# Full and causal attention with residuals, each followed by an expert mixture

A Trainium2 kernel in raw Bass, and a series of changes to it. Each change is traced through the code, then its result is given.

The kernel runs a projection, an attention, a residual add and an expert mixture twice, first without and then with the causal mask, and each phase is a `Block` in which semaphores order the engines. In `attention`, GpSimd builds bf16 split stacks of Q and K for eight quads of four heads, and TensorE turns them into `kt`, `qt_max` and `qt` through two alternating PSUM buffers `unit`, which VectorE empties. Per slot TensorE writes scores into three `score` banks, ScalarE takes the exponential into `probs`, and TensorE accumulates the weighted values in `weighted`. The 38 preparation jobs of the next quad and two `y` jobs for finished halves are threaded between the slots. `unit_filled` and `unit_done` count these jobs, and each fill from the third on waits for the job two before it to be emptied.

## The inputs

The reference program's inputs, by name, type and shape:

~~~text
L0_attn_a_x: float32 [2, 1024, 128]
L0_attn_a_ln_g: float32 [128]
L0_attn_a_ln_b: float32 [128]
L0_attn_a_Wq: float32 [128, 128]
L0_attn_a_bq: float32 [128]
L0_attn_a_Wk: float32 [128, 128]
L0_attn_a_bk: float32 [128]
L0_attn_a_Wv: float32 [128, 128]
L0_attn_a_bv: float32 [128]
L0_attn_b_qkv_kernel: float32 [128, 384]
L0_attn_b_qkv_bias: float32 [1, 384]
L0_ffn_W_up: float32 [64, 1024]
L0_ffn_A_up: float32 [64, 64, 32]
L0_ffn_B_up: float32 [64, 64, 32]
L0_ffn_scale_up: float32 [1]
L0_ffn_bias_up: float32 [4096]
L0_ffn_W_down: float32 [64, 4096]
L0_ffn_A_down: float32 [64, 32, 64]
L0_ffn_B_down: float32 [64, 32, 64]
L0_ffn_scale_down: float32 [1]
L0_ffn_bias_down: float32 [1024]
~~~

## The kernel

This version passes the check below. Parts that the changes do not touch are left out, as marked.

~~~python
from contextlib import ExitStack
import concourse.bass as bass
from concourse import mybir
F32 = mybir.dt.float32
BF16 = mybir.dt.bfloat16
U32 = mybir.dt.uint32
ALU = mybir.AluOpType
ACT = mybir.ActivationFunctionType
AXX = mybir.AxisListType.X
P = 128
BATCH, SEQ, D = 2, 1024, 128
HEADS, HD = 16, 8
TILES = BATCH * SEQ // P
TPB = SEQ // P
QUADS = BATCH * HEADS // 4
EXPERTS = 64
D1, F1 = 32, 64
TOKROWS = D1 * D1 // D
EPS = 1e-5
MASKED = -1e30
BANK = 512
STACK = 64
STACK_USED = 56
class Kernel:
    def __init__(self, nc, a, out):
        self.nc, self.a, self.out = nc, a, out
        self.names = 0
    def sem(self, ctx, name):
        self.names += 1
        return ctx.enter_context(self.nc.semaphore(f"{name}_{self.names}"))
    def sb(self, ctx, name, shape, dt=F32):
        self.names += 1
        return ctx.enter_context(self.nc.sbuf_tensor(f"{name}_{self.names}", shape, dt))
    def banks(self, ctx, n=8):
        self.names += 1
        return [ctx.enter_context(self.nc.psum_tensor(f"bank{i}_{self.names}", [P, BANK], F32)) for i in range(n)]
    def setup(self, ctx):
# ... lines 38 to 59 left out
        with ExitStack() as c:
# ... lines 61 to 68 left out
            JOBS = 1 + F1 // 8 + 1
            @block.sync
            def _(sp):
                sp.dma_start(self.x[:], a["L0_attn_a_x"].rearrange("b (t p) d -> p (b t) d", p=P)).then_inc(x_in, 16)
                sp.dma_start(wu[:], a["L0_ffn_W_up"]).then_inc(loaded, 16)
                sp.dma_start(wd[:], a["L0_ffn_W_down"]).then_inc(loaded, 16)
                sp.dma_start(bu[:], a["L0_ffn_bias_up"].rearrange("(o p) -> o p", p=F1)).then_inc(loaded, 16)
                sp.dma_start(bd[:], a["L0_ffn_bias_down"].rearrange("(o p) -> o p", p=D1)).then_inc(loaded, 16)
                for n, k in enumerate(("Wq", "Wk", "Wv")):
                    sp.dma_start(self.w_qkv[:, n * D:(n + 1) * D], a["L0_attn_a_" + k]).then_inc(x_in, 16)
                sp.dma_start(self.w_qkv_b[:], a["L0_attn_b_qkv_kernel"]).then_inc(x_in, 16)
                for k in ("A_up", "B_up", "A_down", "B_down"):
                    sp.dma_start(self.tab[k][:], a["L0_ffn_" + k].rearrange("e o i -> e (o i)")).then_inc(x_in, 16)
                sp.wait_ge(x_in, 9 * 16)
            @block.scalar
            def _(act):
                for n, k in enumerate(("bq", "bk", "bv")):
                    act.dma_start(self.b_qkv[:, n * D:(n + 1) * D],
                                  a["L0_attn_a_" + k].partition_broadcast(P)).then_inc(const, 16)
                act.dma_start(self.b_qkv_b[:], a["L0_attn_b_qkv_bias"][0].partition_broadcast(P)).then_inc(const, 16)
                act.dma_start(self.ln_g[:], a["L0_attn_a_ln_g"].rearrange("(p o) -> p o", o=1)).then_inc(const, 16)
                act.dma_start(self.ln_b[:], a["L0_attn_a_ln_b"].rearrange("(p o) -> p o", o=1)).then_inc(const, 16)
                act.dma_start(self.scale_up[:], a["L0_ffn_scale_up"].partition_broadcast(P)).then_inc(const, 16)
                act.dma_start(self.scale_dn[:], a["L0_ffn_scale_down"].partition_broadcast(P)).then_inc(const, 16)
                act.wait_ge(const, 8 * 16)
            @block.gpsimd
            def _(pool):
                nc.gpsimd.memset(self.ident[:], 0.0).then_inc(chain, 1)
                nc.gpsimd.memset(self.identb[:], 0.0).then_inc(chain, 1)
                nc.gpsimd.memset(self.mask_qk[:], 0.0).then_inc(chain, 1)
                nc.gpsimd.memset(self.mask_kq[:], 0.0).then_inc(chain, 1)
                nc.gpsimd.memset(self.half_neg[:], -0.5).then_inc(chain, 1)
                nc.gpsimd.iota(self.iota_e[:], pattern=[[1, EXPERTS]], base=0, channel_multiplier=0,
                               allow_small_or_imprecise_dtypes=True).then_inc(chain, 1)
                pool.wait_ge(chain, 6)
                for m in (self.ident, self.identb):
                    nc.gpsimd.affine_select(out=m[:], in_=m[:], pattern=[[-1, P]], compare_op=ALU.not_equal,
                                            fill=1.0, base=0, channel_multiplier=1).then_inc(chain, 1)
                nc.gpsimd.affine_select(out=self.mask_qk[:], in_=self.mask_qk[:], pattern=[[-1, P]],
                                        compare_op=ALU.is_ge, fill=MASKED, base=0,
                                        channel_multiplier=1).then_inc(chain, 1)
                nc.gpsimd.affine_select(out=self.mask_kq[:], in_=self.mask_kq[:], pattern=[[1, P]],
                                        compare_op=ALU.is_ge, fill=MASKED, base=0,
                                        channel_multiplier=-1).then_inc(chain, 1)
            @block.tensor
            def _(pe):
                pe.wait_ge(chain, 10)
                pe.wait_ge(loaded, 4 * 16)
                for r in range(TOKROWS):
                    last = nc.tensor.transpose(bank[0][:, r * 64:(r + 1) * 64], wu[:, r * D:(r + 1) * D],
                                               self.ident[0:64, 0:64])
                last.then_inc(filled, 1)
                for j in range(F1 // 8):
                    if j == 7:
                        pe.wait_ge(evacuated, 1)
                    for o in range(8):
                        for half in range(2):
                            last = nc.tensor.matmul(bank[(1 + j) % 8][64 * half:64 * half + 64, o * 64:(o + 1) * 64],
                                                    wd[:, (8 * j + o) * 64:(8 * j + o + 1) * 64],
                                                    self.ident[0:64, 0:64], start=True, stop=True)
                    last.then_inc(filled, 1)
                pe.wait_ge(evacuated, 2)
                for half in range(2):
                    nc.tensor.matmul(bank[1][64 * half:64 * half + 64, 0:F1], bu[:], self.ident[0:64, 0:64],
                                     start=True, stop=True)
                for g in range(4):
                    last = nc.tensor.matmul(bank[1][32 * g:32 * g + 32, F1:F1 + D1], bd[:], self.ident[0:32, 0:32],
                                            start=True, stop=True)
                last.then_inc(filled, 1)
            @block.vector
            def _(dve):
                for j in range(JOBS):
                    dve.wait_ge(filled, j + 1)
                    b = bank[j % 8]
                    if j == 0:
                        nc.vector.tensor_copy(self.router_up[:].rearrange("p r e -> p (r e)"), b[:]).then_inc(evacuated, 1)
                    elif j < JOBS - 1:
                        nc.vector.tensor_copy(self.router_dn[:, 8 * (j - 1):8 * j, :].rearrange("p o e -> p (o e)"),
                                              b[:]).then_inc(evacuated, 1)
                    else:
                        nc.vector.tensor_copy(self.bias_up[:], b[:, 0:F1]).then_inc(evacuated, 1)
                        nc.vector.tensor_copy(self.bias_dn[:], b[:, F1:F1 + D1]).then_inc(evacuated, 1)
    def layernorm_dve(self, dve, src, dst, s, tag):
# ... lines 152 to 158 left out
        for t in range(TILES):
            nc.vector.tensor_scalar(dst[:, t, :], src[:, t, :], s["meanvar"][:, t, 0:1], s["rstd"][:, t:t + 1],
                                    ALU.subtract, ALU.mult).then_inc(s["normed"], 1)
    def layernorm_pool(self, pool, s, tag):
        nc = self.nc
        pool.wait_ge(s["stat_done"], (2 * tag + 2) * TILES)
        nc.gpsimd.tensor_scalar(s["rstd"][:], s["meanvar"][:, :, 1], EPS, None, ALU.add).then_inc(s["rstd_done"], 1)
        pool.wait_ge(s["rstd_done"], 2 * tag + 1)
        nc.gpsimd.tensor_tensor(s["rstd"][:], s["rstd"][:], self.half_neg[:], ALU.pow).then_inc(s["rstd_done"], 1)
    def layernorm_state(self, c):
# ... lines 169 to 173 left out
    def project(self, causal, qkv):
        nc = self.nc
        with ExitStack() as c:
# ... lines 177 to 187 left out
            TJ = TILES // 4
            @block.tensor
            def _(pe):
                for j in range(TJ):
                    for t in range(4 * j, 4 * j + 4):
                        pe.wait_ge(s["normed"], (norms - 1) * TILES + t + 1)
                        last = nc.tensor.transpose(bank[j][:, (t % 4) * P:(t % 4 + 1) * P], xn[:, t, :], self.ident[:])
                    last.then_inc(filled, 1)
                for t in range(TILES):
                    if t % 4 == 0:
                        pe.wait_ge(by_act, t // 4 + 1)
                    if t >= 4:
                        pe.wait_ge(by_dve, t - 3)
                    nc.tensor.matmul(bank[4 + t % 4][:, 0:3 * D], xt[:, t, :], w[:], start=True,
                                     stop=True).then_inc(filled, 1)
            @block.scalar
            def _(act):
                for j in range(TJ):
                    act.wait_ge(filled, j + 1)
                    dst = xt[:, 4 * j:4 * j + 4, :].rearrange("p t r -> p (t r)")
                    if causal:
                        nc.scalar.activation(dst, bank[j][:], ACT.Identity).then_inc(by_act, 1)
                    else:
                        nc.scalar.activation(dst, bank[j][:], ACT.Identity, bias=self.ln_b[:],
                                             scale=self.ln_g[:]).then_inc(by_act, 1)
            @block.gpsimd
            def _(pool):
                for n in range(norms):
                    self.layernorm_pool(pool, s, n)
            @block.vector
            def _(dve):
                self.layernorm_dve(dve, self.x, xn, s, 0)
                if not causal:
                    dve.wait_ge(s["normed"], TILES)
                    self.layernorm_dve(dve, xn, xn, s, 1)
                for t in range(TILES):
                    dve.wait_ge(filled, TJ + t + 1)
                    src = bank[4 + t % 4][:, 0:3 * D]
                    if causal:
                        nc.vector.tensor_tensor(rows[:, t, :], src, bias[:], ALU.add).then_inc(by_dve, 1)
                    else:
                        b, tt = t // TPB, t % TPB
                        half = qkv[:, 4 * b:4 * b + 4].rearrange("p q (u t h) e -> p (q u) t h e", u=2, h=2)
                        for n in range(3):
                            cut = lambda v: v.rearrange("p (s u h e) -> p s u h e", s=3, h=2, e=HD)[:, n]
                            ins = nc.vector.tensor_tensor(half[:, :, tt, :, n * HD:(n + 1) * HD], cut(src),
                                                          cut(bias[:]), ALU.add)
                        ins.then_inc(by_dve, 1)
            @block.sync
            def _(sp):
                if causal:
                    per = TILES // QUADS
                    by_row = self.scratch_qkv.rearrange("(t p) f -> p t f", p=P)
                    by_pos = self.scratch_qkv.rearrange("r (c f) -> (r c) f", f=24) \
                                             .rearrange("(i n p) f -> p i n f", p=P, i=QUADS)
                    for i in range(QUADS):
                        sp.wait_ge(by_dve, per * (i + 1))
                        sp.dma_start(by_row[:, per * i:per * i + per, :], rows[:, per * i:per * i + per, :]) \
                          .then_inc(stored, 16)
                    for i in range(QUADS):
                        sp.wait_ge(stored, 16 * QUADS)
                        dst = qkv[:, i].rearrange("p (u t h) f -> p u h t f", u=2, h=2)
                        for g in range(4):
                            sp.dma_start(dst[:, g // 2, g % 2], by_pos[:, i, g * TPB:(g + 1) * TPB]).then_inc(back, 16)
                    sp.wait_ge(back, 16 * QUADS * 4)
    def attention(self, causal, qkv, y):
        nc = self.nc
        scale = 1.0 / (2.0 * D) ** 0.5 if causal else 1.0 / HD ** 0.5
        with ExitStack() as c:
            sb, sem = self.sb, self.sem
            q_stack = [sb(c, "q_stack", [P, 2, TPB, 2, STACK], BF16) for _ in range(2)]
            k_stack = [sb(c, "k_stack", [P, 2, TPB, 2, STACK], BF16) for _ in range(2)]
            v_aug = [sb(c, "v_aug", [P, 2, TPB, 2, 32]) for _ in range(2)]
            rest = sb(c, "rest", [P, 4 * TPB, HD])
            kt = [sb(c, "kt", [P, 2, SEQ], BF16) for _ in range(2)]
            qt_max = sb(c, "qt_max", [P, 2, SEQ], BF16)
            qt = [sb(c, "qt", [P, 2, SEQ], BF16) for _ in range(2)]
            mx = sb(c, "mx", [P, 2, TPB, 2])
            NP = 8
            probs = sb(c, "probs", [P, NP, BANK])
            ysum = sb(c, "ysum", [P, BANK])
            yrec = sb(c, "yrec", [P, 2, 4, 4])
            self.names += 1
            unit = [c.enter_context(nc.psum_tensor(f"unit{u}_{self.names}", [P, 2 * BANK], F32)) for u in range(2)]
            score = [c.enter_context(nc.psum_tensor(f"score{u}_{self.names}", [P, BANK], F32)) for u in range(3)]
            weighted = c.enter_context(nc.psum_tensor(f"weighted_{self.names}", [P, BANK], F32))
            blank, link, k_built, q_built, v_built = (sem(c, n) for n in ("blank", "link", "k_built", "q_built", "v_built"))
            unit_filled, unit_done = sem(c, "unit_filled"), sem(c, "unit_done")
            shift_link, shift_ready = sem(c, "shift_link"), sem(c, "shift_ready")
            scores_ready, probs_ready, probs_used = (sem(c, n) for n in ("scores_ready", "probs_ready", "probs_used"))
            sum_copied, norm_link = sem(c, "sum_copied"), sem(c, "norm_link")
            stored = sem(c, "stored")
            block = c.enter_context(nc.Block())
            SLOTS = [(qh, kb, max(0, kb * P - qh * BANK) if causal else 0) for qh in range(2) for kb in range(TPB)
                     if not causal or kb * P < (qh + 1) * BANK]
            NS = len(SLOTS)
            UNITS = 4 * NS
            HALF0 = sum(qh == 0 for qh, _, _ in SLOTS)
            diag = lambda qh, kb: causal and kb * P >= qh * BANK
            PREP = [("k", 0), ("q", 0), ("k", 1), ("q", 1)]
            PREP += [("max", 0, t, g) for t in range(TPB) for g in range(2)]
            PREP += [("max", 1, t, g) for t in range(2) for g in range(2)]
            PREP += [("shifted", 0)]
            PREP += [("max", 1, t, g) for t in range(2, TPB) for g in range(2)]
            PREP += [("shifted", 1)]
            NPREP = len(PREP)
            JOBS = NPREP + 2
            def step_jobs(first, prep, last):
                by_slot = [[] for _ in range(NS + 1)]
                if not first:
                    by_slot[0].append(("y", 1))
                if prep:
                    for n, job in enumerate(PREP):
                        by_slot[min(NS - 1, n * NS // NPREP)].append(job)
                by_slot[HALF0 + 1].append(("y", 0))
                if last:
                    by_slot[NS].append(("y", 1))
                return by_slot
            def jobs_before(i):
                return NPREP if type(i) is int and i == 0 else JOBS * i + NPREP - 1
            def job_parity(i):
                return NPREP % 2 if type(i) is int and i == 0 else (NPREP - 1) % 2
            assert JOBS % 2 == 0
            def job_number(i, first, prep, last, want):
                n = 0
                for jobs in step_jobs(first, prep, last):
                    for job in jobs:
                        if job == want:
                            return jobs_before(i) + n
                        n += 1
            def same_bank_before(u):
                if u >= 3:
                    return 3
                return next(UNITS - v for v in range(UNITS - 1, -1, -1) if v % 3 == u) + u
            def build(pool, i, par, links):
                n = [0]
                def chained(ins):
                    ins.then_inc(link, 1)
                    n[0] += 1
                    pool.wait_ge(link, links + n[0])
                if i >= 2:
                    pool.wait_ge(unit_filled, JOBS * i - 2 * JOBS + NPREP)
                for stack, off, his, mids, lo in ((k_stack[par], HD, (1, 4, 6), (2, 5), 3),
                                                  (q_stack[par], 0, (1, 2, 3), (4, 5), 6)):
                    src = qkv[:, i, :, off:off + HD]
                    part = lambda k: stack[:, :, :, :, 8 * k:8 * k + 8].rearrange("p u t h e -> p (u t h) e")
                    chained(nc.gpsimd.tensor_copy(part(his[0]), src))
                    for k in his[1:]:
                        nc.gpsimd.tensor_copy(part(k), part(his[0])).then_inc(link, 1)
                        n[0] += 1
                    chained(nc.gpsimd.tensor_tensor(rest[:], src, part(his[0]), ALU.subtract))
                    chained(nc.gpsimd.tensor_copy(part(mids[0]), rest[:]))
                    nc.gpsimd.tensor_copy(part(mids[1]), part(mids[0])).then_inc(link, 1)
                    n[0] += 1
                    chained(nc.gpsimd.tensor_tensor(rest[:], rest[:], part(mids[0]), ALU.subtract))
                    nc.gpsimd.tensor_copy(part(lo), rest[:]).then_inc(k_built if off else q_built, 1)
                    pool.wait_ge(k_built if off else q_built, i + 1)
                if i >= 2:
                    pool.wait_ge(probs_used, UNITS * i - UNITS)
                nc.gpsimd.tensor_copy(v_aug[par][:, :, :, :, 0:HD].rearrange("p u t h e -> p (u t h) e"),
                                      qkv[:, i, :, 2 * HD:3 * HD]) \
                  .then_inc(v_built, 1)
                return n[0]
            @block.gpsimd
            def _(pool):
                for b in range(2):
                    nc.gpsimd.memset(k_stack[b][:], 0.0).then_inc(blank, 1)
                    nc.gpsimd.memset(q_stack[b][:], 0.0).then_inc(blank, 1)
                    nc.gpsimd.memset(v_aug[b][:], 0.0).then_inc(blank, 1)
                pool.wait_ge(blank, 6)
                for b in range(2):
                    nc.gpsimd.memset(k_stack[b][:, :, :, :, 0:2], 1.0).then_inc(blank, 1)
                    nc.gpsimd.memset(v_aug[b][:, :, :, :, HD:HD + 1], 1.0).then_inc(blank, 1)
                pool.wait_ge(blank, 10)
                per = build(pool, 0, 0, 0)
                for i in range(1, QUADS):
                    build(pool, i, i % 2, i * per)
            def scores_of(pe, i, par, slot, first):
                qh, kb, off = SLOTS[slot]
                for g in range(4):
                    u = 4 * slot + g
                    back = same_bank_before(u)
                    if not (first and u < 3):
                        pe.wait_ge(probs_ready, i * UNITS + (u - back + 1))
                    rows = slice(64 * (g % 2), 64 * (g % 2) + STACK_USED)
                    out = score[u % 3]
                    ins = nc.tensor.matmul(out[:, off:BANK], kt[par][rows, g // 2, kb * P:kb * P + P],
                                           qt[par][rows, g // 2, qh * BANK + off:(qh + 1) * BANK],
                                           start=True, stop=not diag(qh, kb))
                    if diag(qh, kb):
                        ins = nc.tensor.matmul(out[:, off:off + P], self.identb[:], self.mask_kq[:],
                                               start=False, stop=True)
                    ins.then_inc(scores_ready, 1)
            def weigh(pe, i, par, slot, first):
                qh, kb, off = SLOTS[slot]
                if slot == 0:
                    pe.wait_ge(v_built, i + 1)
                    if not first:
                        pe.wait_ge(sum_copied, 2 * i)
                if slot == HALF0:
                    pe.wait_ge(sum_copied, 2 * i + 1)
                for g in range(4):
                    u = 4 * slot + g
                    pe.wait_ge(probs_ready, i * UNITS + u + 1)
                    nc.tensor.matmul(weighted[32 * g:32 * g + 32, off:BANK], v_aug[par][:, g // 2, kb, g % 2, :],
                                     probs[:, u % NP, off:BANK], start=kb == 0,
                                     stop=slot in (HALF0 - 1, NS - 1)).then_inc(probs_used, 1)
            def unit_job(pe, job, number, static_number, i_prep, par_prep, i):
                ubuf = unit[static_number % 2]
                if not (type(number) is int and number < 2):
                    pe.wait_ge(unit_done, number - 1)
                kind = job[0]
                if kind in ("k", "q", "shifted"):
                    pair = job[1]
                    if kind == "k":
                        pe.wait_ge(k_built, i_prep + 1)
                        src = k_stack[par_prep]
                    else:
                        src = q_stack[par_prep]
                        if kind == "q":
                            pe.wait_ge(q_built, i_prep + 1)
                        else:
                            pe.wait_ge(shift_ready, 2 * i_prep + pair + 1)
                    dst = ubuf[:].bitcast(BF16)
                    for t in range(TPB):
                        ins = nc.tensor.transpose(dst[:, t * P:(t + 1) * P], src[:, pair, t, :, :].rearrange("p h k -> p (h k)"),
                                                  self.identb[:])
                elif kind == "max":
                    _, pair, t, g = job
                    if t == 0 and g == 0:
                        pe.wait_ge(unit_done, number - max_since[pair])
                    rows = slice(64 * g, 64 * g + STACK_USED)
                    width = (t + 1) * P if causal else SEQ
                    for h in range(0, width, BANK):
                        end = min(h + BANK, width)
                        on_diag = causal and end == width
                        ins = nc.tensor.matmul(ubuf[:, h:end], qt_max[rows, pair, t * P:t * P + P],
                                               kt[par_prep][rows, pair, h:end], start=True, stop=not on_diag)
                        if on_diag:
                            ins = nc.tensor.matmul(ubuf[:, width - P:width], self.identb[:], self.mask_qk[:],
                                                   start=False, stop=True)
                else:
                    half = job[1]
                    pe.wait_ge(sum_copied, 2 * i + half + 1)
                    for t in range(4):
                        ins = nc.tensor.transpose(ubuf[:, t * P:(t + 1) * P], ysum[:, t * P:(t + 1) * P], self.ident[:])
                ins.then_inc(unit_filled, 1)
            max_since = {p: PREP.index(("max", p, 0, 0)) - PREP.index(("q", p)) - 1 for p in range(2)}
            def walk(i, first, prep, last):
                n = 0
                for slot, jobs in enumerate(step_jobs(first, prep, last)):
                    for job in jobs:
                        quad = i + 1
                        if job[0] == "y":
                            quad = i - 1 if job[1] == 1 and slot == 0 else i
                        yield slot, job, jobs_before(i) + n, job_parity(i) + n, quad
                        n += 1
            def pe_step(pe, i, par, first=False, prep=True, last=False):
                jobs = list(walk(i, first, prep, last))
                for slot in range(NS):
                    if slot == 0:
                        pe.wait_ge(unit_done, jobs_before(i))
                    scores_of(pe, i, par, slot, first)
                    for s, job, number, static, quad in jobs:
                        if s == slot:
                            unit_job(pe, job, number, static, quad, 1 - par, quad)
                    if slot:
                        weigh(pe, i, par, slot - 1, first)
                weigh(pe, i, par, NS - 1, first)
                for s, job, number, static, quad in jobs:
                    if s == NS:
                        unit_job(pe, job, number, static, quad, 1 - par, quad)
            def drive(engine, step):
                step(engine, 0, 0, first=True)
                with engine.Fori(1, QUADS - 1, 2) as i:
                    step(engine, i, 1)
                    step(engine, i + 1, 0)
                step(engine, QUADS - 1, 1, prep=False, last=True)
            @block.tensor
            def _(pe):
                pe.wait_ge(blank, 10)
                for n, job in enumerate(PREP):
                    unit_job(pe, job, n, n, 0, 0, 0)
                drive(pe, pe_step)
            def copy_sums(act, i, half, first):
                done = i * UNITS + (UNITS if half else 4 * HALF0)
                act.wait_ge(probs_used, done)
                if not (first and half == 0):
                    act.wait_ge(unit_filled, copied_job(i, half, first) + 1)
                nc.scalar.activation(ysum[:], weighted[:], ACT.Copy).then_inc(sum_copied, 1)
            def copied_job(i, half, first):
                if half == 0:
                    return jobs_before(i)
                flat = [j for jobs in step_jobs(first, True, False) for j in jobs]
                return jobs_before(i) + flat.index(("y", 0))
            def act_step(act, i, par, first=False, prep=True, last=False):
                for slot in range(NS):
                    qh, kb, off = SLOTS[slot]
                    for g in range(4):
                        u = 4 * slot + g
                        act.wait_ge(scores_ready, i * UNITS + u + 1)
                        if not (first and u < NP):
                            act.wait_ge(probs_used, i * UNITS + (u - NP + 1))
                        nc.scalar.activation(probs[:, u % NP, off:BANK], score[u % 3][:, off:BANK], ACT.Exp,
                                             scale=scale).then_inc(probs_ready, 1)
                    if slot == HALF0:
                        copy_sums(act, i, 0, first)
                done = i * UNITS + UNITS
                act.wait_ge(probs_used, done)
                if prep:
                    act.wait_ge(unit_filled, copied_job(i, 1, first) + 1)
                else:
                    act.wait_ge(unit_filled, jobs_before(i) + 2)
                nc.scalar.activation(ysum[:], weighted[:], ACT.Copy).then_inc(sum_copied, 1)
            @block.scalar
            def _(act):
                drive(act, act_step)
            def dve_job(dve, job, number, static_number, par_prep, quad, norms):
                ubuf = unit[static_number % 2]
                dve.wait_ge(unit_filled, number + 1)
                kind = job[0]
                if kind in ("k", "q", "shifted"):
                    pair = job[1]
                    dst = {"k": kt[par_prep], "q": qt_max, "shifted": qt[par_prep]}[kind]
                    nc.vector.tensor_copy(dst[:, pair, :], ubuf[:].bitcast(BF16)[:, 0:SEQ]).then_inc(unit_done, 1)
                elif kind == "max":
                    _, pair, t, g = job
                    width = (t + 1) * P if causal else SEQ
                    nc.vector.reduce_max(mx[:, pair, t, g:g + 1], ubuf[:, 0:width], AXX).then_inc(unit_done, 1)
                    if t == TPB - 1 and g == 1:
                        dve.wait_ge(unit_done, number + 1)
                        m = mx[:, pair].rearrange("p t h -> p (t h)")
                        hi = q_stack[par_prep][:, pair, :, :, 0].rearrange("p t h -> p (t h)")
                        lo = q_stack[par_prep][:, pair, :, :, 1].rearrange("p t h -> p (t h)")
                        nc.vector.tensor_scalar(hi, m, -1.0, None, ALU.mult).then_inc(shift_link, 1)
                        dve.wait_ge(shift_link, 2 * quad + pair + 1)
                        nc.vector.scalar_tensor_tensor(out=lo, in0=m, scalar=-1.0, in1=hi, op0=ALU.mult,
                                                       op1=ALU.subtract).then_inc(shift_ready, 1)
                else:
                    half = job[1]
                    sums = ubuf[:, 0:BANK].rearrange("p (t g e) -> p t g e", t=4, g=4)
                    nc.vector.reciprocal(yrec[:, half], sums[:, :, :, HD]).then_inc(norm_link, 1)
                    dve.wait_ge(norm_link, 2 * quad + half + 1)
                    dst = y[:, quad, 4 * half:4 * half + 4, :].rearrange("p t (g e) -> p t g e", g=4)
                    rec = yrec[:, half].unsqueeze(3).broadcast_to([P, 4, 4, HD])
                    nc.vector.tensor_tensor(dst, sums[:, :, :, 0:HD], rec, ALU.mult).then_inc(unit_done, 1)
            def dve_step(dve, i, par, first=False, prep=True, last=False):
                for s, job, number, static, quad in walk(i, first, prep, last):
                    dve_job(dve, job, number, static, 1 - par, quad, None)
            @block.vector
            def _(dve):
                for n, job in enumerate(PREP):
                    dve_job(dve, job, n, n, 0, 0, None)
                drive(dve, dve_step)
            total = JOBS * QUADS
            @block.sync
            def _(sp):
                if causal:
                    sp.wait_ge(unit_done, total)
                    dst = self.scratch_y.rearrange("(n p e) -> p n e", p=P, e=HD)
                    for i in range(QUADS):
                        for t in range(TPB):
                            sp.dma_start(dst[:, i * 32:(i + 1) * 32, :].rearrange("p (g t) e -> p t g e", g=4)[:, t],
                                         y[:, i, t, :].rearrange("p (g e) -> p g e", g=4)).then_inc(stored, 16)
                    sp.wait_ge(stored, 16 * QUADS * TPB)
    def residual(self, causal, y):
        nc = self.nc
        with ExitStack() as c:
            rows = self.sb(c, "yrows", [P, TILES, D])
            back, added = self.sem(c, "back"), self.sem(c, "added")
            block = c.enter_context(nc.Block())
            @block.sync
            def _(sp):
                if causal:
                    sp.dma_start(rows[:], self.scratch_y.rearrange("(t p d) -> p t d", p=P, d=D)).then_inc(back, 16)
            @block.vector
            def _(dve):
                if causal:
                    dve.wait_ge(back, 16)
                    nc.vector.tensor_tensor(self.x[:], self.x[:], rows[:], ALU.add).then_inc(added, 1)
                else:
                    for b in range(BATCH):
                        xv = self.x[:, b * TPB:(b + 1) * TPB, :].rearrange("p t (q e) -> p q t e", q=4)
                        nc.vector.tensor_tensor(xv, xv, y[:, 4 * b:4 * b + 4], ALU.add).then_inc(added, 1)
    def mixture(self, final):
        nc = self.nc
        NT = 16
        with ExitStack() as c:
# ... lines 576 to 597 left out
            ROUTED = 11
            JOBS = [("xt", j) for j in range(4)] + [("tok", j) for j in range(4)]
# ... lines 600 to 608 left out
            BY_TURNS = {"xt", "tok", "fetch_up", "fetch_down", "first_up", "first_down"}
            on_act = [n % 2 == 1 and job[0] in BY_TURNS for n, job in enumerate(JOBS)]
            number = {job: n for n, job in enumerate(JOBS)}
            def emptied(eng, job):
                n = number[job]
                if on_act[n]:
                    eng.wait_ge(by_act, sum(on_act[:n + 1]))
                else:
                    eng.wait_ge(by_dve, n + 1 - sum(on_act[:n + 1]))
            def bank_free(pe, n):
                if n >= 8:
                    emptied(pe, JOBS[n - 8])
            def all_emptied(eng, jobs):
                for who in (False, True):
                    of = [j for j in jobs if on_act[number[j]] == who]
                    if of:
                        emptied(eng, max(of, key=number.get))
# ... lines 626 to 749 left out
            def route(dve, b, layer, n):
                base = ROUTED * (2 * layer + n)
                count = [0]
                def link(ins):
                    count[0] += 1
                    ins.then_inc(top_link, 1)
                    dve.wait_ge(top_link, base + count[0])
# ... lines 757 to 797 left out
            def _(dve):
                self.layernorm_dve(dve, self.x, xn, s, 0)
                for n, job in enumerate(JOBS):
                    if on_act[n]:
                        continue
                    b = bank[n % 8]
                    kind = job[0]
                    dve.wait_ge(filled, n + 1)
                    if kind in BY_TURNS:
                        for dst, src in moves(job, b):
                            nc.vector.tensor_copy(dst, src).then_inc(by_dve, 1)
                    elif kind == "route_up":
                        route(dve, b, 0, job[1])
                    elif kind == "route_down":
                        route(dve, b, 1, job[1])
                    elif kind == "pick_up":
                        for k in range(4):
                            v = pick[:, k // 2, :].rearrange("e (g q t k) -> e q g t k", g=4, q=4, k=2)
                            ins = nc.vector.tensor_copy(v[:, 2 * job[1]:2 * job[1] + 2, :, :, k % 2],
                                                        b[0:EXPERTS, k * P:(k + 1) * P]
                                                        .rearrange("e (q g t) -> e q g t", q=2, g=4))
                        ins.then_inc(by_dve, 1)
                    elif kind == "pick_down":
                        for k in range(4):
                            v = pick[:, k // 2, :].rearrange("e (h t k) -> e h t k", h=2, k=2)
                            ins = nc.vector.tensor_copy(v[:, job[1], :, k % 2], b[0:EXPERTS, k * P:(k + 1) * P])
                        ins.then_inc(by_dve, 1)
                    elif kind == "second_up":
                        _, r, g2 = job
                        dst = hid[:, g2 * 64 + 8 * r:g2 * 64 + 8 * r + 8, :]
                        bias = self.bias_up[:].unsqueeze(1).broadcast_to([P, 8, F1])
                        nc.vector.scalar_tensor_tensor(out=dst, in0=b[:].rearrange("p (t o) -> p t o", t=8),
                                                       scalar=self.scale_up[:], in1=bias, op0=ALU.mult,
                                                       op1=ALU.add).then_inc(by_dve, 1)
                    elif kind == "second_down":
                        bias = self.bias_dn[:].unsqueeze(1).broadcast_to([P, NT, D1])
                        nc.vector.scalar_tensor_tensor(out=yt[:, job[1]].rearrange("p (t o) -> p t o", t=NT),
                                                       in0=b[:].rearrange("p (t o) -> p t o", t=NT),
                                                       scalar=self.scale_dn[:], in1=bias, op0=ALU.mult,
                                                       op1=ALU.add).then_inc(by_dve, 1)
                    elif kind == "back":
                        xv = self.x[:].rearrange("p (q g) d -> p g q d", g=4)[:, job[1]]
                        nc.vector.tensor_tensor(xv, b[:].rearrange("p (q d) -> p q d", q=4), xv, ALU.add) \
                          .then_inc(by_dve, 1)
                    dve_count[0] += 1
            @block.scalar
            def _(act):
                for n, job in enumerate(JOBS):
                    b = bank[n % 8]
                    if on_act[n]:
                        act.wait_ge(filled, n + 1)
                        for dst, src in moves(job, b):
                            nc.scalar.activation(dst, src, ACT.Copy).then_inc(by_act, 1)
                    elif job[0] in ("route_up", "route_down"):
                        r = 2 * (job[0] == "route_down") + job[1]
                        act.wait_ge(top_link, ROUTED * r + 4)
                        nc.scalar.activation(gap[:, job[1], 1:2], gap[:, job[1], 0:1], ACT.Exp).then_inc(exp_ready, 1)
                    elif job[0] == "second_up":
                        _, r, g2 = job
                        emptied(act, job)
                        v = hid[:, g2 * 64 + 8 * r:g2 * 64 + 8 * r + 8, :]
                        nc.scalar.activation(v, v, ACT.Gelu).then_inc(gelu_done, 1)
            @block.gpsimd
            def _(pool):
                self.layernorm_pool(pool, s, 0)
            @block.sync
            def _(sp):
                if final:
                    emptied(sp, ("back", 3))
                    sp.dma_start(self.out.rearrange("b (t p) d -> p (b t) d", p=P), self.x[:]).then_inc(stored, 16)
                    sp.wait_ge(stored, 16)
    def build(self):
        nc = self.nc
        self.scratch_qkv = nc.dram_tensor("scratch_qkv", [BATCH * SEQ, 3 * D], F32, kind="Internal").ap()
        self.scratch_y = nc.dram_tensor("scratch_y", [BATCH * SEQ * D], F32, kind="Internal").ap()
        with ExitStack() as ctx:
            self.setup(ctx)
            for causal in (False, True):
                with ExitStack() as c:
                    y = self.sb(c, "y", [P, QUADS, TPB, 32])
                    with ExitStack() as c2:
                        qkv = self.sb(c2, "qkv", [P, QUADS, 4 * TPB, 24])
                        self.project(causal, qkv)
                        self.attention(causal, qkv, y)
                    self.residual(causal, y)
                self.mixture(final=causal)
_INS = ["L0_attn_a_x", "L0_attn_a_ln_g", "L0_attn_a_ln_b", "L0_attn_a_Wq", "L0_attn_a_bq", "L0_attn_a_Wk",
# ... lines 885 to 887 left out
def kernel(**inputs):
# ... lines 889 to 894 left out
    for name in _INS:
        a = _np.ascontiguousarray(inputs[name])
        arrays[f"in_{name}"] = a
        aps[name] = nc.dram_tensor(f"in_{name}", a.shape, _mybir.dt.from_np(a.dtype), kind="ExternalInput").ap()
    out = nc.dram_tensor("out_0", (BATCH, SEQ, D), F32, kind="ExternalOutput").ap()
# ... lines 900 to 903 left out
~~~

## The check

Each version is built for the chip and then run in the instruction-level simulator with its race detector on. The run must end, and the outputs must be finite and agree with the reference within bounds. A version can fail by a data race (a PSUM bank conflict among them), a semaphore race, a deadlock, NaN or inf, wrong values, a read of memory that it has not written, or a refusal by the build. The simulator fills memory that was never written with NaN and refuses most reads of bytes that still belong to an earlier tile.

## Change 1, to the kernel above

This one passes the check and is taken as given; some later changes start from it.

~~~diff
--- before.py
+++ after.py
@@ -325,7 +325,7 @@
                     ins.then_inc(link, 1)
                     n[0] += 1
                     pool.wait_ge(link, links + n[0])
-                if i >= 2:
+                if not (type(i) is int and i < 2):
                     pool.wait_ge(unit_filled, JOBS * i - 2 * JOBS + NPREP)
                 for stack, off, his, mids, lo in ((k_stack[par], HD, (1, 4, 6), (2, 5), 3),
                                                   (q_stack[par], 0, (1, 2, 3), (4, 5), 6)):
~~~

## Change 2, on top of change 1

~~~diff
--- before.py
+++ after.py
@@ -266,7 +266,7 @@
             NP = 8
             probs = sb(c, "probs", [P, NP, BANK])
             ysum = sb(c, "ysum", [P, BANK])
-            yrec = sb(c, "yrec", [P, 2, 4, 4])
+            yrec = sb(c, "yrec", [P, 4, 4])
             self.names += 1
             unit = [c.enter_context(nc.psum_tensor(f"unit{u}_{self.names}", [P, 2 * BANK], F32)) for u in range(2)]
             score = [c.enter_context(nc.psum_tensor(f"score{u}_{self.names}", [P, BANK], F32)) for u in range(3)]
@@ -342,7 +342,7 @@
                     chained(nc.gpsimd.tensor_tensor(rest[:], rest[:], part(mids[0]), ALU.subtract))
                     nc.gpsimd.tensor_copy(part(lo), rest[:]).then_inc(k_built if off else q_built, 1)
                     pool.wait_ge(k_built if off else q_built, i + 1)
-                if i >= 2:
+                if not (type(i) is int and i < 2):
                     pool.wait_ge(probs_used, UNITS * i - UNITS)
                 nc.gpsimd.tensor_copy(v_aug[par][:, :, :, :, 0:HD].rearrange("p u t h e -> p (u t h) e"),
                                       qkv[:, i, :, 2 * HD:3 * HD]) \
@@ -360,8 +360,10 @@
                     nc.gpsimd.memset(v_aug[b][:, :, :, :, HD:HD + 1], 1.0).then_inc(blank, 1)
                 pool.wait_ge(blank, 10)
                 per = build(pool, 0, 0, 0)
-                for i in range(1, QUADS):
-                    build(pool, i, i % 2, i * per)
+                build(pool, 1, 1, per)
+                with pool.Fori(2, QUADS - 1, 2) as i:
+                    for d in range(2):
+                        build(pool, i + d, d, (i + d) * per)
             def scores_of(pe, i, par, slot, first):
                 qh, kb, off = SLOTS[slot]
                 for g in range(4):
@@ -526,10 +528,10 @@
                 else:
                     half = job[1]
                     sums = ubuf[:, 0:BANK].rearrange("p (t g e) -> p t g e", t=4, g=4)
-                    nc.vector.reciprocal(yrec[:, half], sums[:, :, :, HD]).then_inc(norm_link, 1)
+                    nc.vector.reciprocal(yrec[:], sums[:, :, :, HD]).then_inc(norm_link, 1)
                     dve.wait_ge(norm_link, 2 * quad + half + 1)
                     dst = y[:, quad, 4 * half:4 * half + 4, :].rearrange("p t (g e) -> p t g e", g=4)
-                    rec = yrec[:, half].unsqueeze(3).broadcast_to([P, 4, 4, HD])
+                    rec = yrec[:].unsqueeze(3).broadcast_to([P, 4, 4, HD])
                     nc.vector.tensor_tensor(dst, sums[:, :, :, 0:HD], rec, ALU.mult).then_inc(unit_done, 1)
             def dve_step(dve, i, par, first=False, prep=True, last=False):
                 for s, job, number, static, quad in walk(i, first, prep, last):
~~~

The GpSimd builds of quads 2 to 7 move into a `pool.Fori` loop with a type-based guard on the `probs_used` wait, and `yrec` shrinks to one buffer for both halves. Two things are to be checked: whether each `reciprocal` into `yrec` is ordered after the previous half's `tensor_tensor` reading it, and whether waits in `build` computed from the loop variable reach the values the unrolled code used.

In `dve_job`, `reciprocal` writes `yrec[:]` and the `tensor_tensor` that raises `unit_done` reads it. `norm_link` orders that pair. The next job's write stands behind `dve.wait_ge(unit_filled, number + 1)`, and TensorE fills job `number` after `pe.wait_ge(unit_done, number - 1)`, which covers jobs up to `number - 2`. Up to step 6, prep jobs separate the `y` jobs. Step 7 has `prep=False`: `jobs_before(7)` is 317, so job 317 is quad 6 half 1 and job 318 is quad 7 half 0. Job 318 is filled at `unit_done` 317, while job 317's `tensor_tensor` raises it to 318. Job 318's `sum_copied` wait reaches ScalarE, which waits on TensorE's counts. The second `reciprocal` overwrites `yrec` with no completed order after that read.

`pool.Fori(2, QUADS - 1, 2)` takes 2, 4, 6, and `d` adds 0 or 1. The guards pass, `40 * i - 42` and, in the first attention, `64 * i - 64` keep their values, and `(i + d) * per` keeps 14 links per quad. This place holds.

The Trainium skill's VectorE page measures stale read-after-write; this write-after-read breaks the race detector's rule.

Verdict: it fails with a data race.

Result: the version failed with a data race.

~~~text
RaceCondition: Single-core race (core 0)
WRITE(yrec_66) without proper synchronization with prior op READ(yrec_66) which is DVE instruction #519, but this WRITE is only synchronized with DVE instructions through #518.
Prior Instruction I-4649 : DVE TensorTensor wait:S[norm_link_81]>=14 out=[dt.float32@y_35_set+1664:[[2048, 128], [1, 128]]] in=[dt.float32@unit1_67_set:[[1024, 128], [32, 16], [1, 8]], dt.float32@yrec_66_set:[[16, 128], [1, 16], [0, 8]]] op=AluOpType.mult  update:S[unit_done_74]++1
Current Instruction I-4651 : DVE Reciprocal wait:S[unit_filled_73]>=319 out=[dt.float32@yrec_66_set:[[16, 128], [1, 16]]] in=[dt.float32@unit0_67_set+8:[[1024, 128], [32, 16]]]  update:S[norm_link_81]++1
~~~

## Change 3, on top of change 1

~~~diff
--- before.py
+++ after.py
@@ -266,7 +266,7 @@
             NP = 8
             probs = sb(c, "probs", [P, NP, BANK])
             ysum = sb(c, "ysum", [P, BANK])
-            yrec = sb(c, "yrec", [P, 2, 4, 4])
+            yrec = sb(c, "yrec", [P, 4, 4])
             self.names += 1
             unit = [c.enter_context(nc.psum_tensor(f"unit{u}_{self.names}", [P, 2 * BANK], F32)) for u in range(2)]
             score = [c.enter_context(nc.psum_tensor(f"score{u}_{self.names}", [P, BANK], F32)) for u in range(3)]
@@ -321,11 +321,14 @@
                 return next(UNITS - v for v in range(UNITS - 1, -1, -1) if v % 3 == u) + u
             def build(pool, i, par, links):
                 n = [0]
+                def wait(s, value):
+                    pool.wait_ge(s, value)
+                    pool.wait_ge(blank, 10)
                 def chained(ins):
                     ins.then_inc(link, 1)
                     n[0] += 1
                     pool.wait_ge(link, links + n[0])
-                if not (type(i) is int and i < 2):
+                if i >= 2:
                     pool.wait_ge(unit_filled, JOBS * i - 2 * JOBS + NPREP)
                 for stack, off, his, mids, lo in ((k_stack[par], HD, (1, 4, 6), (2, 5), 3),
                                                   (q_stack[par], 0, (1, 2, 3), (4, 5), 6)):
@@ -341,9 +344,9 @@
                     n[0] += 1
                     chained(nc.gpsimd.tensor_tensor(rest[:], rest[:], part(mids[0]), ALU.subtract))
                     nc.gpsimd.tensor_copy(part(lo), rest[:]).then_inc(k_built if off else q_built, 1)
-                    pool.wait_ge(k_built if off else q_built, i + 1)
-                if i >= 2:
-                    pool.wait_ge(probs_used, UNITS * i - UNITS)
+                    wait(k_built if off else q_built, i + 1)
+                if not (type(i) is int and i < 2):
+                    wait(probs_used, UNITS * i - UNITS)
                 nc.gpsimd.tensor_copy(v_aug[par][:, :, :, :, 0:HD].rearrange("p u t h e -> p (u t h) e"),
                                       qkv[:, i, :, 2 * HD:3 * HD]) \
                   .then_inc(v_built, 1)
@@ -360,8 +363,10 @@
                     nc.gpsimd.memset(v_aug[b][:, :, :, :, HD:HD + 1], 1.0).then_inc(blank, 1)
                 pool.wait_ge(blank, 10)
                 per = build(pool, 0, 0, 0)
-                for i in range(1, QUADS):
-                    build(pool, i, i % 2, i * per)
+                build(pool, 1, 1, per)
+                with pool.Fori(2, QUADS - 1, 2) as i:
+                    for d in range(2):
+                        build(pool, i + d, d, (i + d) * per)
             def scores_of(pe, i, par, slot, first):
                 qh, kb, off = SLOTS[slot]
                 for g in range(4):
@@ -526,10 +531,10 @@
                 else:
                     half = job[1]
                     sums = ubuf[:, 0:BANK].rearrange("p (t g e) -> p t g e", t=4, g=4)
-                    nc.vector.reciprocal(yrec[:, half], sums[:, :, :, HD]).then_inc(norm_link, 1)
+                    nc.vector.reciprocal(yrec[:], sums[:, :, :, HD]).then_inc(norm_link, 1)
                     dve.wait_ge(norm_link, 2 * quad + half + 1)
                     dst = y[:, quad, 4 * half:4 * half + 4, :].rearrange("p t (g e) -> p t g e", g=4)
-                    rec = yrec[:, half].unsqueeze(3).broadcast_to([P, 4, 4, HD])
+                    rec = yrec[:].unsqueeze(3).broadcast_to([P, 4, 4, HD])
                     nc.vector.tensor_tensor(dst, sums[:, :, :, 0:HD], rec, ALU.mult).then_inc(unit_done, 1)
             def dve_step(dve, i, par, first=False, prep=True, last=False):
                 for s, job, number, static, quad in walk(i, first, prep, last):
~~~

Quads 2 to 7 are built in a `pool.Fori` loop, some waits gain a second wait on `blank`, the `unit_filled` guard becomes `i >= 2`, and `yrec` becomes one buffer. Two things are to be checked: whether `i >= 2` on the loop variable keeps the `unit_filled` wait for every looped quad, and whether each `reciprocal` is ordered after the previous read of `yrec`.

The loop passes `i + d`, running over quads 2 to 7, so no looped quad lies on the skipped side of `i >= 2`. The awaited value is 40 * i - 42. For quad 2 that is 38, the length of `PREP`, whose last job `("shifted", 1)` reads `q_stack[0]`. For quad 3 it is 78, past step 0's jobs 38 to 76. The extra waits ask for `blank` 10, which six and four memsets reached before the first `build`. This place holds.

Every `y` job now writes and reads the same `yrec[:]`. A job's `reciprocal` waits for `unit_filled` at `number + 1`, and TensorE's fill of that job waits for `unit_done` at `number - 1`. The job directly before is therefore outside the order. Step 7 has no prep jobs, and `walk` numbers quad 6 half 1 as 317 and quad 7 half 0 as 318. Fill 318 needs only 317 finished jobs, numbers 0 to 316. The `tensor_tensor` of job 317 may still be reading `yrec` as far as any semaphore shows when job 318's `reciprocal` writes it, which is a data race.

Verdict: it fails with a data race.

Result: the version failed with a data race.

~~~text
RaceCondition: Single-core race (core 0)
WRITE(yrec_66) without proper synchronization with prior op READ(yrec_66) which is DVE instruction #519, but this WRITE is only synchronized with DVE instructions through #518.
Prior Instruction I-4659 : DVE TensorTensor wait:S[norm_link_81]>=14 out=[dt.float32@y_35_set+1664:[[2048, 128], [1, 128]]] in=[dt.float32@unit1_67_set:[[1024, 128], [32, 16], [1, 8]], dt.float32@yrec_66_set:[[16, 128], [1, 16], [0, 8]]] op=AluOpType.mult  update:S[unit_done_74]++1
Current Instruction I-4661 : DVE Reciprocal wait:S[unit_filled_73]>=319 out=[dt.float32@yrec_66_set:[[16, 128], [1, 16]]] in=[dt.float32@unit0_67_set+8:[[1024, 128], [32, 16]]]  update:S[norm_link_81]++1
~~~

## Change 4, on top of change 1

~~~diff
--- before.py
+++ after.py
@@ -266,7 +266,7 @@
             NP = 8
             probs = sb(c, "probs", [P, NP, BANK])
             ysum = sb(c, "ysum", [P, BANK])
-            yrec = sb(c, "yrec", [P, 2, 4, 4])
+            yrec = sb(c, "yrec", [P, 4, 4])
             self.names += 1
             unit = [c.enter_context(nc.psum_tensor(f"unit{u}_{self.names}", [P, 2 * BANK], F32)) for u in range(2)]
             score = [c.enter_context(nc.psum_tensor(f"score{u}_{self.names}", [P, BANK], F32)) for u in range(3)]
@@ -321,12 +321,15 @@
                 return next(UNITS - v for v in range(UNITS - 1, -1, -1) if v % 3 == u) + u
             def build(pool, i, par, links):
                 n = [0]
+                def wait(s, value):
+                    pool.wait_ge(s, value)
+                    pool.wait_ge(blank, 10)
                 def chained(ins):
                     ins.then_inc(link, 1)
                     n[0] += 1
-                    pool.wait_ge(link, links + n[0])
+                    wait(link, links + n[0])
                 if not (type(i) is int and i < 2):
-                    pool.wait_ge(unit_filled, JOBS * i - 2 * JOBS + NPREP)
+                    wait(unit_filled, JOBS * i - 2 * JOBS + NPREP)
                 for stack, off, his, mids, lo in ((k_stack[par], HD, (1, 4, 6), (2, 5), 3),
                                                   (q_stack[par], 0, (1, 2, 3), (4, 5), 6)):
                     src = qkv[:, i, :, off:off + HD]
@@ -526,10 +529,10 @@
                 else:
                     half = job[1]
                     sums = ubuf[:, 0:BANK].rearrange("p (t g e) -> p t g e", t=4, g=4)
-                    nc.vector.reciprocal(yrec[:, half], sums[:, :, :, HD]).then_inc(norm_link, 1)
+                    nc.vector.reciprocal(yrec[:], sums[:, :, :, HD]).then_inc(norm_link, 1)
                     dve.wait_ge(norm_link, 2 * quad + half + 1)
                     dst = y[:, quad, 4 * half:4 * half + 4, :].rearrange("p t (g e) -> p t g e", g=4)
-                    rec = yrec[:, half].unsqueeze(3).broadcast_to([P, 4, 4, HD])
+                    rec = yrec[:].unsqueeze(3).broadcast_to([P, 4, 4, HD])
                     nc.vector.tensor_tensor(dst, sums[:, :, :, 0:HD], rec, ALU.mult).then_inc(unit_done, 1)
             def dve_step(dve, i, par, first=False, prep=True, last=False):
                 for s, job, number, static, quad in walk(i, first, prep, last):
~~~

Waits on `link` and `unit_filled` in `build` are each followed by a wait on `blank`, and `yrec` becomes one buffer shared by both halves. Two things are to be checked: whether `blank` has reached 10 and stays there at every added wait, and whether each `reciprocal` into `yrec` is ordered after the `tensor_tensor` that reads the previous half's values, including in the last step.

`blank` is raised by six memsets, then by four, and `pool.wait_ge(blank, 10)` stands before `per = build(pool, 0, 0, 0)`. The semaphore only rises inside `attention`, so each `pool.wait_ge(blank, 10)` added by `wait` is already met. The wait on `link` or `unit_filled` in front of it keeps its value, so this place holds.

The one `yrec` is written by `reciprocal` and read by the following `tensor_tensor`, whose increment of `unit_done` marks the read finished. Through step 6 at least one prep job lies between two `y` jobs, and `pe.wait_ge(unit_done, number - 1)` then covers the earlier read. The last step holds `y` jobs alone: 317 for quad 6 half 1, 318 and 319 for quad 7. Job 318's fill waits for `unit_done` 317, and job 317's read brings 318. VectorE itself waits only for `unit_filled` 319 before writing.

No semaphore ties that write to the finished read. Jobs 318 and 319 repeat the gap, but 317 and 318 come first. This write-after-read breaks the race detector's rule, and queue order does not close this race.

Verdict: it fails with a data race.

Result: the version failed with a data race.

~~~text
RaceCondition: Single-core race (core 0)
WRITE(yrec_66) without proper synchronization with prior op READ(yrec_66) which is DVE instruction #519, but this WRITE is only synchronized with DVE instructions through #518.
Prior Instruction I-4736 : DVE TensorTensor wait:S[norm_link_81]>=14 out=[dt.float32@y_35_set+1664:[[2048, 128], [1, 128]]] in=[dt.float32@unit1_67_set:[[1024, 128], [32, 16], [1, 8]], dt.float32@yrec_66_set:[[16, 128], [1, 16], [0, 8]]] op=AluOpType.mult  update:S[unit_done_74]++1
Current Instruction I-4738 : DVE Reciprocal wait:S[unit_filled_73]>=319 out=[dt.float32@yrec_66_set:[[16, 128], [1, 16]]] in=[dt.float32@unit0_67_set+8:[[1024, 128], [32, 16]]]  update:S[norm_link_81]++1
~~~

## Change 5, to the kernel above

~~~diff
--- before.py
+++ after.py
@@ -284,6 +284,7 @@
             UNITS = 4 * NS
             HALF0 = sum(qh == 0 for qh, _, _ in SLOTS)
             diag = lambda qh, kb: causal and kb * P >= qh * BANK
+            SPREAD = 0.94
             PREP = [("k", 0), ("q", 0), ("k", 1), ("q", 1)]
             PREP += [("max", 0, t, g) for t in range(TPB) for g in range(2)]
             PREP += [("max", 1, t, g) for t in range(2) for g in range(2)]
@@ -308,13 +309,6 @@
             def job_parity(i):
                 return NPREP % 2 if type(i) is int and i == 0 else (NPREP - 1) % 2
             assert JOBS % 2 == 0
-            def job_number(i, first, prep, last, want):
-                n = 0
-                for jobs in step_jobs(first, prep, last):
-                    for job in jobs:
-                        if job == want:
-                            return jobs_before(i) + n
-                        n += 1
             def same_bank_before(u):
                 if u >= 3:
                     return 3
@@ -362,9 +356,9 @@
                 per = build(pool, 0, 0, 0)
                 for i in range(1, QUADS):
                     build(pool, i, i % 2, i * per)
-            def scores_of(pe, i, par, slot, first):
+            def scores_of(pe, i, par, slot, first, heads):
                 qh, kb, off = SLOTS[slot]
-                for g in range(4):
+                for g in heads:
                     u = 4 * slot + g
                     back = same_bank_before(u)
                     if not (first and u < 3):
@@ -435,28 +429,32 @@
             max_since = {p: PREP.index(("max", p, 0, 0)) - PREP.index(("q", p)) - 1 for p in range(2)}
             def walk(i, first, prep, last):
                 n = 0
-                for slot, jobs in enumerate(step_jobs(first, prep, last)):
+                for place, jobs in enumerate(step_jobs(first, prep, last)):
                     for job in jobs:
                         quad = i + 1
                         if job[0] == "y":
-                            quad = i - 1 if job[1] == 1 and slot == 0 else i
-                        yield slot, job, jobs_before(i) + n, job_parity(i) + n, quad
+                            quad = i - 1 if job[1] == 1 and place < 2 * NS else i
+                        yield place, job, jobs_before(i) + n, job_parity(i) + n, quad
                         n += 1
             def pe_step(pe, i, par, first=False, prep=True, last=False):
                 jobs = list(walk(i, first, prep, last))
+                def jobs_at(place):
+                    for at, job, number, static, quad in jobs:
+                        if at == place:
+                            unit_job(pe, job, number, static, quad, 1 - par, quad)
+                pe.wait_ge(unit_done, jobs_before(i))
                 for slot in range(NS):
-                    if slot == 0:
-                        pe.wait_ge(unit_done, jobs_before(i))
-                    scores_of(pe, i, par, slot, first)
-                    for s, job, number, static, quad in jobs:
-                        if s == slot:
-                            unit_job(pe, job, number, static, quad, 1 - par, quad)
+                    scores_of(pe, i, par, slot, first, (0, 1))
+                    jobs_at(2 * slot)
+                    scores_of(pe, i, par, slot, first, (2, 3))
                     if slot:
                         weigh(pe, i, par, slot - 1, first)
-                weigh(pe, i, par, NS - 1, first)
-                for s, job, number, static, quad in jobs:
-                    if s == NS:
-                        unit_job(pe, job, number, static, quad, 1 - par, quad)
+                    elif not first:
+                        weigh(pe, i - 1, 1 - par, NS - 1, False)
+                    jobs_at(2 * slot + 1)
+                if last:
+                    weigh(pe, i, par, NS - 1, first)
+                    jobs_at(2 * NS)
             def drive(engine, step):
                 step(engine, 0, 0, first=True)
                 with engine.Fori(1, QUADS - 1, 2) as i:
@@ -469,17 +467,15 @@
                 for n, job in enumerate(PREP):
                     unit_job(pe, job, n, n, 0, 0, 0)
                 drive(pe, pe_step)
-            def copy_sums(act, i, half, first):
-                done = i * UNITS + (UNITS if half else 4 * HALF0)
-                act.wait_ge(probs_used, done)
-                if not (first and half == 0):
-                    act.wait_ge(unit_filled, copied_job(i, half, first) + 1)
+            flat = [job for jobs in step_jobs(False, True, False) for job in jobs]
+            Y1_AT, Y0_AT = flat.index(("y", 1)), flat.index(("y", 0))
+            def copy_sums(act, i, half, first=False, alone=False):
+                act.wait_ge(probs_used, i * UNITS + (UNITS if half else 4 * HALF0))
+                if half:
+                    act.wait_ge(unit_filled, jobs_before(i) + 2 if alone else JOBS * i + NPREP + Y0_AT)
+                elif not first:
+                    act.wait_ge(unit_filled, jobs_before(i) + (0 if alone else Y1_AT) + 1)
                 nc.scalar.activation(ysum[:], weighted[:], ACT.Copy).then_inc(sum_copied, 1)
-            def copied_job(i, half, first):
-                if half == 0:
-                    return jobs_before(i)
-                flat = [j for jobs in step_jobs(first, True, False) for j in jobs]
-                return jobs_before(i) + flat.index(("y", 0))
             def act_step(act, i, par, first=False, prep=True, last=False):
                 for slot in range(NS):
                     qh, kb, off = SLOTS[slot]
@@ -490,15 +486,12 @@
                             act.wait_ge(probs_used, i * UNITS + (u - NP + 1))
                         nc.scalar.activation(probs[:, u % NP, off:BANK], score[u % 3][:, off:BANK], ACT.Exp,
                                              scale=scale).then_inc(probs_ready, 1)
-                    if slot == HALF0:
-                        copy_sums(act, i, 0, first)
-                done = i * UNITS + UNITS
-                act.wait_ge(probs_used, done)
-                if prep:
-                    act.wait_ge(unit_filled, copied_job(i, 1, first) + 1)
-                else:
-                    act.wait_ge(unit_filled, jobs_before(i) + 2)
-                nc.scalar.activation(ysum[:], weighted[:], ACT.Copy).then_inc(sum_copied, 1)
+                        if slot == 1 and g == 1 and not first:
+                            copy_sums(act, i - 1, 1)
+                        if slot == HALF0 + 1 and g == 1:
+                            copy_sums(act, i, 0, first, not prep)
+                if last:
+                    copy_sums(act, i, 1, alone=True)
             @block.scalar
             def _(act):
                 drive(act, act_step)
~~~

Each slot's scores are issued in two pairs of heads with jobs between them, and the last `weigh` and `copy_sums` of a quad move into the next step. Two things are to be checked: whether each `copy_sums` waits for the transposes reading the previous `ysum`, and whether places from `step_jobs` match those in `walk` and `pe_step`, so every `y` job follows the scores its `sum_copied` wait needs.

In the first attention `NS` is 16 and `HALF0` 8. `flat` holds `("y", 1)`, then 24 prep jobs, then `("y", 0)`, so `Y1_AT` is 0 and `Y0_AT` 25. For half 1 of quads 0 to 6, `copy_sums` waits for `unit_filled` 40 * i + 63, and quad i's `("y", 0)` is job 40 * i + 62; for quad 7 it waits for 319, and `("y", 0)` is job 318. For half 0 of quads 1 to 7 it waits for 40 * i + 38, and the preceding `("y", 1)` is job 40 * i + 37. This place holds.

`step_jobs` still puts `("y", 0)` at index `HALF0 + 1`, 9, but `pe_step` now counts half slots: `jobs_at(2 * slot + 1)` reaches 9 in slot 4. TensorE has then issued 20 scores, and the job waits for `sum_copied` 1. ScalarE's first copy comes after slot 9, `g == 1`, yet its next exponential, unit 20, waits for `scores_ready` 21. That score is in slot 5, behind TensorE's wait, and the Trainium skill's TensorE page keeps matmuls in program order. VectorE waits for this `y` fill. The circle is closed.

Step 1 would also run `("y", 1)` before quad 0's last `weigh`, but step 0 never finishes.

Verdict: it deadlocks.

Result: the version deadlocked.

~~~text
DeadlockException: Deadlock detected!
simulate(): machine quiescent with 41 timeline(s) still parked — deadlock:
  core 0 I-1134: parked on DeviceAcquire { device: Engine { engine: PE, component: WAIT_STAGE }, role: OTHER, parts: DeviceParts { mask: 65535, mode: 0 } }
  core 0 I-1134: parked on SemWait { wait: SyncWait { sync_type: semaphore, id: 126, ant_name: Some("sum_copied_80"), wait_mode: sem_ge_imm, wait_value: Some(1), wait_reg: None }, receive_overhead_ns: 29 }
  core 0 I-1135: parked on DeviceAcquire { device: Engine { engine: PE, component: WAIT_STAGE }, role: OTHER, parts: DeviceParts { mask: 65535, mode: 0 } }
  core 0 I-1136: parked on DeviceAcquire { device: Engine { engine: PE, component: WAIT_STAGE }, role: OTHER, parts: DeviceParts { mask: 65535, mode: 0 } }
[cut]
~~~
